# A change to a kernel

A Trainium2 kernel in raw Bass. Each change is traced through the code before it is run; then its result is given, and at the end why.

## The inputs

From the reference program:

~~~python
kernel_name = 'mk_gps_d1_gnn_r8_83e2a5'
~~~

The reference program's inputs, by name, type and shape:

~~~text
x: float32 [12500, 256]
src: int32 [200000]
dst: int32 [200000]
edge_weight: float32 [200000]
L0_gnn_weight: float32 [256, 256]
L0_mix_Wq: float32 [256, 256]
L0_mix_bq: float32 [256]
L0_mix_Wk: float32 [256, 256]
L0_mix_bk: float32 [256]
L0_mix_Wv: float32 [256, 256]
L0_mix_bv: float32 [256]
L0_mix_Wo: float32 [256, 256]
L0_mix_bo: float32 [256]
L0_mix_W1: float32 [256, 1024]
L0_mix_b1: float32 [1024]
L0_mix_W2: float32 [1024, 256]
L0_mix_b2: float32 [256]
L0_mix_ln1_g: float32 [256]
L0_mix_ln1_b: float32 [256]
L0_mix_ln2_g: float32 [256]
L0_mix_ln2_b: float32 [256]
L0_ffn_sW1: float32 [256, 256]
L0_ffn_sb1: float32 [256]
L0_ffn_sW2: float32 [256, 128]
L0_ffn_sb2: float32 [128]
L0_ffn_sW3: float32 [128, 256]
L0_ffn_sb3: float32 [256]
L0_ffn_eW1: float32 [4, 256, 128]
L0_ffn_eb1: float32 [4, 128]
L0_ffn_eW2: float32 [4, 128, 64]
L0_ffn_eb2: float32 [4, 64]
L0_ffn_eW3: float32 [4, 64, 256]
L0_ffn_eb3: float32 [4, 256]
L0_ffn_gW: float32 [256, 4]
L0_ffn_gb: float32 [4]
~~~

## The kernel

This version passes the check below. Parts that the changes do not touch are left out, as marked.

~~~python
from contextlib import ExitStack
import concourse.bass as bass
from concourse import mybir
ALU = mybir.AluOpType
ACT = mybir.ActivationFunctionType
AX = mybir.AxisListType
F32, BF16, I32 = mybir.dt.float32, mybir.dt.bfloat16, mybir.dt.int32
N, D, E = 12500, 256, 200000
T = 125
NT = N // T
P = 128
H2 = D // P
# ... lines 13 to 16 left out
FC = FF // P
# ... lines 18 to 20 left out
SC = COLS // STREAMS
BODY = 4
TURNS = NT // BODY
RANKS = SC // (2 * TURNS)
HALF = RANKS // 2
BATCH = HALF * STREAMS
CH = 16
GROUPS = -(-((E + NT * (P - 1)) // P) // (2 * CH)) * 2
CHUNKS = GROUPS * CH
CPP = 16
CPART = CHUNKS // CPP
GROUP = CH * P
SLOTS = (GROUPS + 2) * GROUP
# ... lines 34 to 40 stand in the diff
        self.engine, self.sem, self.base, self.n = engine, sem, base, 0
    def issue(self, instruction):
        self.n += 1
        instruction.then_inc(self.sem, 1)
    def settle(self):
        self.engine.wait_ge(self.sem, self.base + self.n)
    def then(self, instruction):
        self.issue(instruction)
        self.settle()
def build(nc, x, src, dst, edge_weight, Wg, Wq, bq, Wk, bk, Wv, bv, Wo, bo, W1, b1, W2, b2, g1, be1, g2, be2,
          sW1, sb1, sW2, sb2, sW3, sb3, eW1, eb1, eW2, eb2, eW3, eb3, gW, gb, out):
    ctx = ExitStack()
    with ctx:
        def sb(name, shape, dt=F32):
            return ctx.enter_context(nc.sbuf_tensor(name, shape, dt))
        def sem(name):
            return ctx.enter_context(nc.semaphore(name))
        def sems(name, n):
            return [sem(f"{name}{i}") for i in range(n)]
        banks = [ctx.enter_context(nc.psum_tensor(f"bank{i}", [P, 512], F32)) for i in range(8)]
        support_d = nc.dram_tensor("support_rows", [N, D], F32, kind="Internal").ap()
        xn_d = nc.dram_tensor("xn_rows", [N, D], F32, kind="Internal").ap()
        q_d = nc.dram_tensor("q_phi", [NT, P, H2 * T], F32, kind="Internal").ap()
        table_d = nc.dram_tensor("edge_table", [SLOTS, RW], F32, kind="Internal").ap()
        binof_d = nc.dram_tensor("chunk_offsets", [CHUNKS], I32, kind="Internal").ap()
        wg = sb("wg", [P, H2, D])
        wq, wk, wv, wo = (sb(n, [P, H2, D]) for n in ("wq", "wk", "wv", "wo"))
# ... lines 68 to 76 left out
        bqc, b1c = sb("bqc", [P, H2]), sb("b1c", [P, FC])
        sb1c, sb2c = sb("sb1c", [P, H2]), sb("sb2c", [P, 1])
        eb1c, eb2c = sb("eb1c", [P, NE]), sb("eb2c", [EH2, NE])
        rows = {n: sb(n, [T, D]) for n in ("bkr", "bvr", "bor", "g1r", "be1r", "b2r", "g2r", "be2r", "sb3r")}
        gbr = sb("gbr", [T, NE])
        ident = sb("ident", [P, P])
        iota_n = sb("iota_n", [P, T])
        ones_b = sb("ones_b", [T, P], BF16)
        before = sb("before", [T, T], BF16)
# ... lines 86 to 93 left out
        acc = sb("acc", [T, NT, D])
# ... lines 95 to 98 left out
        acc_flat = acc[:, :, :].rearrange("p a b -> p (a b)")
        top = [0]
        def carve(shape, dt=F32, memory=work):
            words = 1
            for s in shape[1:]:
                words *= s
            words = words if dt != BF16 else -(-words // 2)
            a = memory[0:shape[0], top[0]:top[0] + words]
            top[0] += words
            assert top[0] <= memory.shape[1], top[0]
            if dt != F32:
                a = a.bitcast(dt)
            if len(shape) > 2:
                names = "abcd"[:len(shape) - 1]
                a = a.rearrange(f"p ({' '.join(names)}) -> p {' '.join(names)}",
                                **{k: s for k, s in zip(names, shape[1:])})
            return a
        src_i, dst_i = (carve([T, COLS], I32, acc_flat) for _ in range(2))
        wgt, grp, srcf = (carve([T, COLS], F32, acc_flat) for _ in range(3))
        iota_i = carve([T, P], I32, acc_flat)
        zeros = carve([GROUPS + 2, ZEROS], F32, acc_flat)
        hist = carve([T, STREAMS, NT], F32, acc_flat)
        total, chunks_f, nothing, first, cum, ended = (carve([T, NT], F32, acc_flat) for _ in range(6))
        chunks_i = carve([T, NT], I32, acc_flat)
        chunk_i, bin_i = (carve([CPART, CPP], I32, acc_flat) for _ in range(2))
        chunk_f, bin_f = (carve([CPART, CPP], F32, acc_flat) for _ in range(2))
# ... lines 125 to 130 left out
        slot_i, slot_t = carve([T, BATCH], I32), carve([T, BATCH], I32)
        addr = [carve([T, BATCH], I32) for _ in range(2)]
        ring = [carve([T, BATCH, RW]) for _ in range(2)]
        ln, ln2 = carve([T, 16]), carve([T, 16])
        spread_top = top[0]
        qT = [carve([P, H2 * T]) for _ in range(BODY)]
        xr = [carve([T, D]) for _ in range(BODY)]
        xo = [carve([T, D]) for _ in range(BODY)]
        zr = carve([T, H2, HPH])
        at = carve([T, D])
        atT, x1T = carve([P, H2 * T]), carve([P, H2 * T])
        r1 = carve([T, D])
        x1 = [carve([T, D]) for _ in range(2)]
# ... lines 144 to 154 stand in the diff
        onehot = [carve([P, 2, T]) for _ in range(AHEAD)]
        recs = [carve([P, CH, RW]) for _ in range(2)]
        gidx = [carve([P, CH], I32) for _ in range(2)]
        binof = carve([1, CHUNKS], I32)
        top[0] = 0
        yn, res = ([carve([T, D]) for _ in range(2)] for _ in range(2))
        yT = carve([P, H2 * T])
        s1T, e1T = carve([P, H2, T]), carve([P, NE, T])
        s2T, e2T = carve([P, T]), carve([EH2 + 1, NE, T])
        lne = carve([T, 16])
        logit, soft, chosen, rank4 = (carve([T, NE]) for _ in range(4))
        beats, ties = carve([T, NE, NE]), carve([T, NE, NE])
        gstat = carve([T, 4])
        gwt = [carve([T, NE]) for _ in range(2)]
        gate = sem("gate")
        loads, made, pool_step, edges_in = sem("loads"), sem("made"), sem("pool_step"), sem("edges_in")
        dve_step, hist_hot, hist_mm = sem("dve_step"), sem("hist_hot"), sem("hist_mm")
        base_made, bins_out, bins_in = sem("base_made"), sem("bins_out"), sem("bins_in")
        hot_made, rank_ps, rank_read, rank_next = sem("hot_made"), sem("rank_ps"), sem("rank_read"), sem("rank_next")
# ... lines 174 to 184 stand in the diff
        at_ps, at_made, atT_ps, atT_made, wo_ps, r1_made, x1_made, x1T_ps, x1T_made, h_ps, h_made, ff_ps, ff_read = (
            sem(n) for n in ("at_ps", "at_made", "atT_ps", "atT_made", "wo_ps", "r1_made", "x1_made", "x1T_ps",
                             "x1T_made", "h_ps", "h_made", "ff_ps", "ff_read"))
        var1_made, std1_made, var2_made, std2_made = (sem(n) for n in ("var1_made", "std1_made", "var2_made", "std2_made"))
        recs_in, landed = sems("recs_in", 2), sems("landed", 8)
        recs_used, gidx_made, onehot_made, pair_ps, acc_step = (sem(n) for n in (
            "recs_used", "gidx_made", "onehot_made", "pair_ps", "acc_step"))
        e_step, yn_made, yT_ps, yT_made, l1_ps, l1_made, l2_ps, l2_made, l3_ps, l3_read, gate_read, res_made = (
            sem(n) for n in ("e_step", "yn_made", "yT_ps", "yT_made", "l1_ps", "l1_made", "l2_ps", "l2_made",
                             "l3_ps", "l3_read", "gate_read", "res_made"))
        var_made, rstd_made = sem("var_made"), sem("rstd_made")
        gexp_go, gexp_made = sem("gexp_go"), sem("gexp_made")
        out_stored = sems("out_stored", 2)
        def moments(steps, dve, source, stats):
# ... lines 199 to 213 stand in the diff
        blocks = [(w[:, :, :], d.rearrange("(h p) n -> p h n", p=P)) for w, d in
                  ((wg, Wg), (wq, Wq), (wk, Wk), (wv, Wv), (wo, Wo), (w1, W1), (w2, W2), (sw1, sW1), (sw2, sW2), (gw, gW))]
        blocks += [(sw3[:, :], sW3), (ew2[:, :, :], eW2.rearrange("e p n -> p e n")),
                   (ew3[0:EH2, :, :], eW3.rearrange("e p n -> p e n")),
                   (ew3[EH2:EH2 + 1, :, :], eb3.rearrange("(a e) n -> a e n", a=1))]
        blocks += [(ew1[:, :, e, :], eW1[e].rearrange("(h p) n -> p h n", p=P)) for e in range(NE)]
        broadcasts = [(rows[n][:, :], d.partition_broadcast(T)) for n, d in
                      (("bkr", bk), ("bvr", bv), ("bor", bo), ("g1r", g1), ("be1r", be1), ("b2r", b2), ("g2r", g2),
                       ("be2r", be2), ("sb3r", sb3))] + [(gbr[:, :], gb.partition_broadcast(T))]
        n_loads = len(columns) + len(blocks) + len(broadcasts)
        with nc.Block() as block:
            @block.sync
            def _(sp):
                for a, d in ((src_i, src), (dst_i, dst), (wgt, edge_weight)):
                    sp.dma_start(a, d.rearrange("(p c) -> p c", p=T)).then_inc(edges_in, 16)
                for a, d in blocks + broadcasts:
                    sp.dma_start(a, d).then_inc(loads, 16)
# ... lines 231 to 238 stand in the diff
                sp.wait_ge(loads, 16 * n_loads)
                sp.wait_ge(base_made, 1)
                sp.dma_start(binof_d.rearrange("(p c) -> p c", p=CPART), bin_i).then_inc(bins_out, 16)
                sp.wait_ge(bins_out, 16)
            @block.gpsimd
            def _(pool):
                pool.iota(iota_i, pattern=[[1, P]], base=0, channel_multiplier=0).then_inc(made, 1)
                pool.iota(chunk_i, pattern=[[1, CPP]], base=0, channel_multiplier=CPP).then_inc(made, 1)
                pool.iota(iota_n[:, :], pattern=[[1, T]], base=0, channel_multiplier=0,
                          allow_small_or_imprecise_dtypes=True).then_inc(pool_step, 1)
                pool.memset(zeros, 0.0).then_inc(made, 1)
                pool.memset(kvb[:, :, :], 0.0).then_inc(made, 1)
                pool.memset(ident[:, :], 0.0).then_inc(pool_step, 1)
# ... lines 252 to 255 left out
                pool.memset(eps[:, 0:1], LN_EPS).then_inc(pool_step, 1)
                pool.memset(eps[:, 1:2], -0.5).then_inc(pool_step, 1)
                pool.wait_ge(pool_step, 8)
                pool.affine_select(out=ident[:, :], in_=ident[:, :], compare_op=ALU.not_equal, fill=1.0, base=0,
# ... lines 260 to 275 left out
            def _(dve):
                s = Steps(dve, dve_step)
# ... lines 278 to 280 left out
                s.then(dve.tensor_scalar(grp, srcf, -float(T // 2), 1.0 / T, ALU.add, ALU.mult))
                s.then(dve.tensor_scalar(grp, grp, MAGIC, None, ALU.add))
                s.then(dve.tensor_scalar(grp, grp, -MAGIC, None, ALU.add))
# ... lines 284 to 287 left out
                with dve.Fori(0, SC // 2) as i:
                    for h in range(2):
                        dve.wait_ge(hist_mm, 2 * i + h + 1)
                        dve.tensor_tensor(hot[h], groups[:, :, bass.ds(2 * i + h, 1)].to_broadcast([T, STREAMS, NT]),
# ... lines 292 to 295 left out
                s.then(dve.tensor_reduce(total, hist.rearrange("p k b -> p b k"), AX.X, ALU.add))
                s.then(dve.tensor_scalar(chunks_i, total, float(P - 1), None, ALU.add))
                s.then(dve.tensor_scalar(chunks_i, chunks_i, 7, None, ALU.logical_shift_right))
                s.then(dve.tensor_copy(chunks_f, chunks_i))
                s.then(dve.memset(nothing, 0.0))
                s.then(dve.tensor_tensor_scan(cum, chunks_f, nothing, 0.0, ALU.add, ALU.add))
                s.then(dve.tensor_tensor(first, cum, chunks_f, ALU.subtract))
                s.then(dve.tensor_scalar(base[:, 0, :], first, float(P), None, ALU.mult))
                for k in range(1, STREAMS):
                    s.then(dve.tensor_tensor(base[:, k, :], base[:, k - 1, :], hist[:, k - 1, :], ALU.add))
                s.then(dve.tensor_copy(chunk_f, chunk_i))
                for q in range(CPP):
                    s.then(dve.tensor_scalar(ended[0:CPART], cum[0:CPART], chunk_f[:, q:q + 1], None, ALU.is_le))
                    s.then(dve.tensor_reduce(bin_f[:, q:q + 1], ended[0:CPART], AX.X, ALU.add))
                s.then(dve.tensor_scalar(bin_f, bin_f, float(NT - 1), float(D), ALU.min, ALU.mult))
                dve.tensor_copy(bin_i, bin_f).then_inc(base_made, 1)
                s.then(dve.tensor_scalar(grp, grp, -float(T), None, ALU.mult))
                s.then(dve.tensor_tensor(rec[:, :, 1], srcf, grp, ALU.add))
# ... lines 314 to 316 left out
            def _(pe):
                counts = banks[7][:, 0:STREAMS * NT]
                pe.sem_inc(hist_mm, 2)
                pe.wait_ge(pool_step, 12)
                pe.wait_ge(hist_hot, 1)
                pe.matmul(counts, zero_b[:, :], hot[0].rearrange("p k b -> p (k b)"), start=True, stop=False,
                          skip_group_check=True)
                with pe.Fori(0, SC // 2) as i:
                    for h in range(2):
                        pe.wait_ge(hist_hot, 2 * i + h + 1)
                        pe.matmul(counts, ones_b[:, :], hot[h].rearrange("p k b -> p (k b)"), start=False, stop=False,
                                  skip_group_check=True).then_inc(hist_mm, 1)
# ... lines 329 to 331 left out
        def rank_hot(dve, r, h):
            dve.wait_ge(rank_next, r + 1)
            dve.tensor_tensor(hot[h], groups[:, :, bass.ds(r, 1)].to_broadcast([T, STREAMS, NT]),
                              iota_b[:, :].unsqueeze(1).to_broadcast([T, STREAMS, NT]), ALU.is_equal).then_inc(hot_made, 1)
        def rank_product(dve, r, u):
            dve.wait_ge(rank_ps, r + 1)
            dve.tensor_tensor(prod, ranks.rearrange("p (k b) -> p k b", k=STREAMS), hot[u % 2],
                              ALU.mult).then_inc(rank_read, 1)
        def rank_reduce(dve, r, u):
            dve.wait_ge(rank_read, r + 1)
            dve.tensor_reduce(slot_f[:, u * STREAMS:(u + 1) * STREAMS], prod, AX.X, ALU.add).then_inc(rank_step, 1)
        def rank_before(pe, r, h):
            pe.wait_ge(hot_made, r + 1)
            pe.matmul(ranks, before[:, :], hot[h].rearrange("p k b -> p (k b)"), start=False, stop=False,
                      skip_group_check=True).then_inc(rank_ps, 1)
        def rank_advance(pe, r, h):
            pe.wait_ge(rank_read, r + 1)
            pe.matmul(ranks, upto[:, :], hot[h].rearrange("p k b -> p (k b)"), start=False, stop=False,
                      skip_group_check=True).then_inc(rank_next, 1)
        def addresses(dve, turn, b, s):
            dve.wait_ge(rank_step, RANKS * turn + HALF * (b + 1))
# ... lines 353 to 355 left out
            s.then(dve.tensor_scalar(slot_i, slot_i, 7, CH - 1, ALU.logical_shift_right, ALU.bitwise_and))
            dve.wait_ge(scattered[b], 16 * BATCH * turn + 16)
            dve.tensor_tensor(addr[b], slot_i, slot_t, ALU.bitwise_or).then_inc(addr_made, 1)
        def ring_records(act, turn, b):
            act.wait_ge(scattered[b], 16 * BATCH * turn + 16)
            act.sem_inc(gate, 1)
            act.copy(ring[b].rearrange("p (u k) w -> p k u w", u=HALF),
                     records[:, :, bass.ds(RANKS * turn + HALF * b, HALF), :]).then_inc(ring_made, 1)
        def scatter(pool, turn, b):
            pool.wait_ge(addr_made, 2 * turn + b + 1)
            pool.wait_ge(ring_made, 2 * turn + b + 1)
            pool.sem_inc(pool_go, 1)
            for c in range(BATCH):
                pool.indirect_dma_start(table_d, bass.IndirectOffsetOnAxis(addr[b][:, c:c + 1], 0), ring[b][:, c, :],
                                        None).then_inc(scattered[b], 16)
        kv_sum = [banks[1][:, 0:P + 1], banks[2][:, 0:P + 1]]
# ... lines 372 to 381 stand in the diff
                    for b in range(2):
# ... lines 383 to 494 stand in the diff
                        q = slice(h * DH, (h + 1) * DH)
                        dve.tensor_copy(kvb[q, f, q], kv_sum[f][q, q]).then_inc(kvb_made, 1)
                        dve.tensor_copy(kvb[q, f, P + h:P + h + 1], kv_sum[f][q, P:P + 1]).then_inc(kvb_made, 1)
        with nc.Block() as block:
            @block.sync
            def _(sp):
                def load(i, j):
                    t = BODY * i + j
                    sp.wait_ge(mix_used, t + 1)
                    sp.dma_start(qT[j], q_d[bass.ds(t, 1)].rearrange("t p c -> (t p) c")).then_inc(mix_in[j], 16)
                    sp.dma_start(xr[j], xn_d[bass.ds(t * T, T), :]).then_inc(mix_in[j], 16)
                    sp.dma_start(xo[j], x[bass.ds(t * T, T), :]).then_inc(mix_in[j], 16)
                with sp.Fori(0, TURNS) as i:
                    for j in range(BODY):
                        load(i, j)
            @block.gpsimd
            def _(pool):
                with pool.Fori(TURNS, 2 * TURNS) as i:
                    for b in range(2):
                        scatter(pool, i, b)
                for b in range(2):
                    pool.wait_ge(scattered[b], 16 * BATCH * 2 * TURNS + 16)
            attn = banks[1][0:T, 0:H2 * KVW]
            @block.tensor
            def _(pe):
# ... lines 520 to 525 left out
                def turn_attention(t):
                    pe.wait_ge(at_made, t + 1)
                    for f in range(H2):
                        mm = pe.transpose(banks[2][:, f * T:(f + 1) * T], at[:, f * P:(f + 1) * P], ident[0:T, 0:T])
# ... lines 530 to 536 left out
                def turn_x1(t, j):
                    pe.wait_ge(x1_made, t + 1)
                    for f in range(H2):
                        mm = pe.transpose(banks[4][:, f * T:(f + 1) * T], x1[j % 2][:, f * P:(f + 1) * P],
                                          ident[0:T, 0:T])
# ... lines 542 to 549 left out
                def narrow(t):
                    pe.wait_ge(h_made, t + 1)
                    pe.wait_ge(ff_read, t + 1)
# ... lines 553 to 555 left out
                def turn(i, last=False):
                    for j in range(BODY):
                        t, r = BODY * i + j, RANKS * (i + TURNS) + 2 * j
                        front = not (last and j == BODY - 1)
                        n = (i, j + 1) if j < BODY - 1 else (i + 1, 0)
                        rank_before(pe, r, 0)
                        if front:
                            attend(*n)
                        pe.wait_ge(x1T_made, t + 1)
                        widen(t, range(0, 4))
                        if front:
                            turn_attention(t + 1)
                        widen(t, range(4, 6))
                        if front:
                            project(t + 1)
                        rank_advance(pe, r, 0)
                        widen(t, range(6, 8))
                        rank_before(pe, r + 1, 1)
                        narrow(t)
                        rank_advance(pe, r + 1, 1)
                        if front:
                            turn_x1(t + 1, j + 1)
# ... lines 578 to 582 left out
                with pe.Fori(0, TURNS - 1) as i:
                    turn(i)
                turn(TURNS - 1, last=True)
            @block.scalar
            def _(act):
                def copies(t):
                    act.wait_ge(atT_ps, t + 1)
                    act.copy(atT, banks[2][:, 0:H2 * T]).then_inc(atT_made, 1)
                def hidden(t, c):
                    act.wait_ge(h_ps, 2 * t + c + 1)
                    for m in range(c * FC // 2, (c + 1) * FC // 2):
                        mm = act.activation(hT[:, m, :], banks[5 + c][:, m % 4 * T:(m % 4 + 1) * T], ACT.Relu,
                                            bias=b1c[:, m:m + 1])
                    if c:
                        mm.then_inc(h_made, 1)
                def x1_copy(t):
                    act.wait_ge(x1T_ps, t + 1)
                    act.copy(x1T, banks[4][:, 0:H2 * T]).then_inc(x1T_made, 1)
                def turn(i, first=False, last=False):
                    for j in range(BODY):
                        t = BODY * i + j
                        front = not (last and j == BODY - 1)
                        if j % 2 == 0:
                            ring_records(act, i + TURNS, j // 2)
                        if not (first and j == 0):
                            deviation(t - 1, var2_made, std2_made, ln2)
                        hidden(t, 0)
                        if front:
                            copies(t + 1)
                        hidden(t, 1)
                        if front:
                            deviation(t + 1, var1_made, std1_made, ln)
                            x1_copy(t + 1)
                def deviation(t, variance, made, stats):
                    act.wait_ge(variance, t + 1)
                    act.activation(stats[:, 9:10], stats[:, 7:8], ACT.Sqrt, bias=eps[:, 0:1]).then_inc(made, 1)
                copies(0)
                deviation(0, var1_made, std1_made, ln)
                x1_copy(0)
                turn(0, first=True)
                with act.Fori(1, TURNS - 1) as i:
                    turn(i)
                turn(TURNS - 1, last=True)
                deviation(NT - 1, var2_made, std2_made, ln2)
            @block.vector
            def _(dve):
                def normalise(b, i, j):
                    t = BODY * i + j
                    dve.wait_ge(at_ps, t + 1)
                    halves = attn.rearrange("p (f c) -> p f c", f=H2)
                    b.then(dve.tensor_scalar(zr, halves[:, :, P:KVW], 1e-6, None, ALU.add))
                    b.then(dve.reciprocal(zr, zr))
                    for f in range(H2):
                        mm = dve.tensor_tensor(at[:, f * P:(f + 1) * P].rearrange("p (h e) -> p h e", h=HPH),
                                               halves[:, f, 0:P].rearrange("p (h e) -> p h e", h=HPH),
                                               zr[:, f, :].unsqueeze(2).to_broadcast([T, HPH, DH]), ALU.mult)
                    mm.then_inc(at_made, 1)
                def first_norm(b, i, j, between=None):
# ... lines 641 to 645 left out
                    dve.sem_inc(var1_made, 1)
# ... lines 647 to 653 left out
                    dve.sem_inc(x1_made, 1)
                def second_moments(b, t, j):
# ... lines 656 to 659 left out
                    dve.tensor_tensor(r2, banks[7][0:T, 0:D], x1[j % 2], ALU.add).then_inc(ff_read, 1)
                    dve.wait_ge(ff_read, t + 2)
                    moments(b, dve, r2, ln2)
                    dve.sem_inc(var2_made, 1)
                def second_norm(b, t, j):
# ... lines 665 to 669 left out
                    dve.sem_inc(mix_used, 1)
                def turn(i, first=False, last=False):
                    b = Steps(dve, b_step, B_FRONT + B_STEPS * i - (0 if first else B_BACK))
                    for j in range(BODY):
                        t, r = BODY * i + j, RANKS * (i + TURNS) + 2 * j
                        front = not (last and j == BODY - 1)
                        back = not (first and j == 0)
                        n = (i, j + 1) if j < BODY - 1 else (i + 1, 0)
                        rank_hot(dve, r, 0)
                        if back:
                            second_moments(b, t - 1, (j - 1) % BODY)
                        if front:
                            normalise(b, *n)
                        rank_product(dve, r, 2 * j % HALF)
                        if front:
                            b.issue(dve.tensor_tensor(xr[n[1]], xr[n[1]], rows["bor"][:, :], ALU.add))
                        rank_reduce(dve, r, 2 * j % HALF)
                        if back:
                            second_norm(b, t - 1, (j - 1) % BODY)
                        rank_hot(dve, r + 1, 1)
                        if front:
                            first_norm(b, *n, between=lambda: rank_product(dve, r + 1, 2 * j % HALF + 1))
                        else:
                            rank_product(dve, r + 1, 2 * j % HALF + 1)
                        rank_reduce(dve, r + 1, 2 * j % HALF + 1)
                        if j % 2:
                            addresses(dve, i + TURNS, j // 2, b)
                    assert last or b.n == B_STEPS - B_BACK * first, b.n
                    return b
# ... lines 699 to 710 left out
        with nc.Block() as block:
            @block.sync
            def _(sp):
                sp.dma_start(binof, binof_d.rearrange("(a c) -> a c", a=1)).then_inc(bins_in, 16)
                table_groups = table_d.rearrange("(g p c) w -> g p (c w)", p=P, c=CH)
                def load(g, h):
                    sp.dma_start(recs[h].rearrange("p c w -> p (c w)"),
                                 table_groups[bass.ds(g, 1)].rearrange("g p c -> (g p) c")).then_inc(recs_in[h], 16)
                load(0, 0)
                load(1, 1)
                with sp.Fori(0, GROUPS // 2) as i:
                    for h in range(2):
                        sp.wait_ge(recs_used, 2 * i + h + 1)
                        load(2 * i + h + 2, h)
                for h in range(2):
                    sp.wait_ge(recs_in[h], 16 * (GROUPS // 2 + 1))
            @block.gpsimd
            def _(pool):
                with pool.Fori(0, GROUPS // 2) as i:
                    for h in range(2):
                        for q in range(4):
# ... lines 732 to 734 left out
                            pool.sem_inc(pool_go, 1)
# ... lines 736 to 754 left out
            def _(dve):
# ... lines 756 to 767 left out
                with dve.Fori(0, GROUPS // 2) as i:
                    for h in range(2):
# ... lines 770 to 774 left out
                        for p in range(PAIRS):
                            if p == PAIRS - 2:
                                dve.wait_ge(onehot_made, PAIRS * (g + 1))
                                dve.sem_inc(recs_used, 1)
                            dve.wait_ge(pair_ps, PAIRS * (g + 2) + p + 1)
                            for c in range(2):
                                a = acc_flat[:, bass.ds(columns[2 * p + c], D)]
                                dve.wait_ge(acc_step, CH * g + 2 * p + c + 8)
                                dve.tensor_tensor(a, products[p % AHEAD][:, c * D:(c + 1) * D], a, ALU.add).then_inc(acc_step, 1)
# ... lines 784 to 787 left out
        with nc.Block() as block:
            @block.sync
            def _(sp):
                with sp.Fori(0, NT // 2) as i:
                    for h in range(2):
                        sp.wait_ge(res_made, 2 * i + h + 1)
                        sp.dma_start(out[bass.ds((2 * i + h) * T, T), :], res[h]).then_inc(out_stored[h], 16)
                for h in range(2):
                    sp.wait_ge(out_stored[h], 16 * (NT // 2) + 16)
# ... lines 797 to 856 left out
            def _(act):
                def copy_y(t):
                    act.wait_ge(yT_ps, t + 1)
                    act.copy(yT, banks[0][:, 0:H2 * T]).then_inc(yT_made, 1)
                def hidden(t):
# ... lines 862 to 868 left out
                    act.activation(soft, soft, ACT.Exp).then_inc(gexp_made, 1)
                    act.wait_ge(l2_ps, t + 1)
                    act.activation(s2T, banks[2][:, H2 * T:(H2 + 1) * T], ACT.Relu, bias=sb2c[:, 0:1])
                    for e in range(NE):
                        mm = act.activation(e2T[0:EH2, e, :], banks[4][0:EH2, e * T:(e + 1) * T], ACT.Relu,
                                            bias=eb2c[:, e:e + 1])
                    mm.then_inc(l2_made, 1)
                    act.wait_ge(gexp_go, 2 * t + 2)
                    act.activation(soft, soft, ACT.Exp).then_inc(gexp_made, 1)
# ... lines 878 to 886 left out
            def _(dve):
                def norm(e, t, h):
                    row = acc_flat[:, bass.ds(t * D, D)]
                    moments(e, dve, row, lne)
                    dve.tensor_scalar(lne[:, 9:10], lne[:, 7:8], LN_EPS, None, ALU.add).then_inc(var_made, 1)
                    dve.wait_ge(rstd_made, t + 1)
                    dve.tensor_scalar(yn[h], row, lne[:, 6:7], lne[:, 8:9], ALU.subtract, ALU.mult).then_inc(yn_made, 1)
                    dve.wait_ge(yn_made, t + 1)
                def route(e, t, h):
                    dve.wait_ge(l1_ps, t + 1)
                    dve.tensor_tensor(logit, banks[1][0:T, 0:NE], gbr[:, :], ALU.add).then_inc(gate_read, 1)
                    dve.wait_ge(gate_read, t + 2)
                    e.then(dve.tensor_reduce(gstat[:, 0:1], logit, AX.X, ALU.max))
                    dve.tensor_scalar(soft, logit, gstat[:, 0:1], None, ALU.subtract).then_inc(gexp_go, 1)
# ... lines 901 to 913 left out
                    dve.tensor_scalar(soft, logit, gstat[:, 0:1], None, ALU.subtract).then_inc(gexp_go, 1)
# ... lines 915 to 919 left out
                def combine(e, t, h, use):
# ... lines 921 to 927 left out
                    dve.sem_inc(l3_read, 1)
                    dve.sem_inc(res_made, 1)
# ... lines 930 to 970 left out
~~~

## The check

Each version is built for the chip and then run in the instruction-level simulator with its race detector on. The run must end, and the outputs must be finite and agree with the reference within bounds. A version can fail by a data race, a semaphore race, a deadlock, NaN or inf, wrong values, a read of memory that it has not written, or a refusal by the build. The simulator fills memory that was never written with NaN and refuses most reads of bytes that still belong to an earlier tile.

## Change 1, to the kernel above

~~~diff
--- before.py
+++ after.py
@@ -34,7 +34,7 @@
 assert RANKS * 2 * TURNS == SC and SC * STREAMS == COLS and COLS * T == E and CPP * CPART == CHUNKS and CPART <= T
 ZEROS = GROUP * RW // 2
 LN_EPS = 1e-5
-A_STEPS, B_STEPS, B_FRONT, B_BACK, E_STEPS, E_FRONT = 68, 80, 10, 8, 46, 20
+A_STEPS, A_FRONT, B_STEPS, B_FRONT, B_BACK, E_STEPS, E_FRONT = 31, 23, 80, 10, 8, 46, 20
 KVW = P + HPH
 class Steps:
     def __init__(self, engine, sem, base=0):
@@ -144,11 +144,15 @@
         r2 = carve([T, D])
         hT = carve([P, FC, T])
         top[0] = spread_top
-        xnT, qb, qe = (carve([P, H2 * T]) for _ in range(3))
+        qe, qr = (carve([P, H2 * T]) for _ in range(2))
+        xnT = [carve([P, H2 * T]) for _ in range(2)]
         qphi = [carve([P, H2 * T]) for _ in range(2)]
         top[0] = 0
-        xt, xn, sup = ([carve([T, D], F32, acc_flat) for _ in range(2)] for _ in range(3))
-        kb, ke, kphi = (carve([T, D], F32, acc_flat) for _ in range(3))
+        xt, xn = ([carve([T, D], F32, acc_flat) for _ in range(BODY)] for _ in range(2))
+        sup = [carve([T, D], F32, acc_flat) for _ in range(2)]
+        stats6, mean_var = carve([T, 6], F32, acc_flat), carve([T, BODY, 2], F32, acc_flat)
+        var4, rstd4, t4 = (carve([T, BODY], F32, acc_flat) for _ in range(3))
+        kb, ke, kr, kphi = (carve([T, D], F32, acc_flat) for _ in range(4))
         vt = carve([T, H2, P + 1], F32, acc_flat)
         top[0] = 0
         rowbuf = [[carve([P, D]) for _ in range(CH)] for _ in range(2)]
@@ -174,11 +178,12 @@
         rank_step, addr_made, ring_made, pool_go = sem("rank_step"), sem("addr_made"), sem("ring_made"), sem("pool_go")
         scattered = sems("scattered", 2)
         x_in = sems("x_in", BODY)
-        x_used, a_step, xn_made, xT_ps, xnT_made = (sem(n) for n in ("x_used", "a_step", "xn_made", "xT_ps", "xnT_made"))
-        sup_ps, kv_ps, q_ps, sup_read, kv_read, qb_made = (sem(n) for n in (
-            "sup_ps", "kv_ps", "q_ps", "sup_read", "kv_read", "qb_made"))
-        km_made, ke_made, qm_made, qe_made, kphi_made, qphi_made, kv_added = (sem(n) for n in (
-            "km_made", "ke_made", "qm_made", "qe_made", "kphi_made", "qphi_made", "kv_added"))
+        a_step, xn_made, xT_ps, xnT_made = (sem(n) for n in ("a_step", "xn_made", "xT_ps", "xnT_made"))
+        sup_ps, kv_ps, q_ps, sup_read, kv_read = (sem(n) for n in (
+            "sup_ps", "kv_ps", "q_ps", "sup_read", "kv_read"))
+        kb_made, ke_made, qe_made, kphi_made, qphi_made, kv_added = (sem(n) for n in (
+            "kb_made", "ke_made", "qe_made", "kphi_made", "qphi_made", "kv_added"))
+        xn_stored = sems("xn_stored", BODY)
         stored = sems("stored", BODY)
         mix_in = sems("mix_in", BODY)
         sums_open, kvb_made, mix_used, b_step = sem("sums_open"), sem("kvb_made"), sem("mix_used"), sem("b_step")
@@ -199,15 +204,6 @@
             steps.then(dve.bn_stats(stats[:, 0:6], source))
             dve.sem_inc(gate, 1)
             steps.then(dve.bn_aggr(stats[:, 6:8], stats[:, 0:6]))
-        def rsqrt_newton(steps, dve, stats):
-            value, y, t = stats[:, 9:10], stats[:, 8:9], stats[:, 10:11]
-            steps.then(dve.tensor_scalar(value, stats[:, 7:8], LN_EPS, None, ALU.add))
-            steps.then(dve.tensor_scalar(t.bitcast(I32), value.bitcast(I32), 1, None, ALU.logical_shift_right))
-            steps.then(dve.tensor_scalar(y.bitcast(I32), t.bitcast(I32), -1.0, float(0x5F3759DF), ALU.mult, ALU.add))
-            for _ in range(3):
-                steps.then(dve.scalar_tensor_tensor(t, y, value, y, ALU.mult, ALU.mult))
-                steps.then(dve.tensor_scalar(t, t, -0.5, 1.5, ALU.mult, ALU.add))
-                steps.then(dve.tensor_tensor(y, y, t, ALU.mult))
         columns = [(bqc[:, :], bq.rearrange("(h p) -> p h", p=P)), (b1c[:, :], b1.rearrange("(h p) -> p h", p=P)),
                    (sb1c[:, :], sb1.rearrange("(h p) -> p h", p=P)), (sb2c[:, :], sb2.rearrange("(h p) -> p h", p=P)),
                    (eb1c[:, :], eb1.rearrange("e p -> p e")), (eb2c[:, :], eb2.rearrange("e p -> p e"))]
@@ -231,8 +227,8 @@
                 with nc.allow_non_contiguous_dma(reason="bias columns, once"):
                     for a, d in columns:
                         sp.dma_start(a, d).then_inc(loads, 16)
-                for s, n in ((rank_next, 2), (x_used, 2), (sup_read, 1), (kv_read, 1), (kv_added, 1),
-                             (stored[2], 48), (stored[3], 48), (mix_used, BODY), (ff_read, 1),
+                for s, n in ((rank_next, 2), (kphi_made, 1), (qphi_made, 1), (sup_read, 1), (kv_read, 1), (kv_added, 1),
+                             (stored[2], 32), (stored[3], 32), (mix_used, BODY), (ff_read, 1),
                              (pair_ps, 2 * PAIRS), (acc_step, 2 * AHEAD), (l3_read, 1), (gate_read, 1),
                              (out_stored[0], 16), (out_stored[1], 16)):
                     sp.sem_inc(s, n)
@@ -372,10 +368,26 @@
         with nc.Block() as block:
             @block.sync
             def _(sp):
-                with sp.Fori(0, TURNS) as i:
+                def turn(i, last=False):
                     for j in range(BODY):
-                        sp.wait_ge(x_used, BODY * i + j + 1)
-                        sp.dma_start(xt[j % 2], x[bass.ds((BODY * i + j) * T, T), :]).then_inc(x_in[j], 16)
+                        sp.wait_ge(xn_made, BODY * i + j + 1)
+                        sp.dma_start(xn_d[bass.ds((BODY * i + j) * T, T), :], xn[j]).then_inc(xn_stored[j], 16)
+                        if not last:
+                            sp.dma_start(xt[j], x[bass.ds((BODY * i + BODY + j) * T, T), :]).then_inc(x_in[j], 16)
+                    for j in range(BODY):
+                        t = BODY * i + j
+                        sp.wait_ge(sup_read, t + 2)
+                        sp.dma_start(support_d[bass.ds(t * T, T), :], sup[j % 2]).then_inc(stored[j], 16)
+                        sp.wait_ge(qphi_made, t + 2)
+                        sp.dma_start(q_d[bass.ds(t, 1)].rearrange("t p c -> (t p) c"), qphi[j % 2]).then_inc(stored[j], 16)
+                for j in range(BODY):
+                    sp.dma_start(xt[j], x[j * T:(j + 1) * T, :]).then_inc(x_in[j], 16)
+                with sp.Fori(0, TURNS - 1) as i:
+                    turn(i)
+                turn(TURNS - 1, last=True)
+                for j in range(BODY):
+                    sp.wait_ge(stored[j], 32 * (TURNS + (j >= 2)))
+                    sp.wait_ge(xn_stored[j], 16 * TURNS)
             @block.gpsimd
             def _(pool):
                 with pool.Fori(0, TURNS) as i:
@@ -383,112 +395,149 @@
                         scatter(pool, i, b)
             @block.tensor
             def _(pe):
+                def turn_x(t, j):
+                    pe.wait_ge(xn_made, t + 1)
+                    for f in range(H2):
+                        mm = pe.transpose(banks[3][:, f * T:(f + 1) * T], xn[j][:, f * P:(f + 1) * P], ident[0:T, 0:T])
+                    mm.then_inc(xT_ps, 1)
+                def turn(i, last=False):
+                    for j in range(BODY):
+                        t, r = BODY * i + j, RANKS * i + 2 * j
+                        rows_T = [xnT[j % 2][:, f * T:(f + 1) * T] for f in range(H2)]
+                        rank_before(pe, r, 0)
+                        pe.wait_ge(xnT_made, t + 1)
+                        pe.wait_ge(kv_read, t + 1)
+                        for n, w in enumerate((wk, wv)):
+                            for f in range(H2):
+                                mm = pe.matmul(banks[5][0:T, n * D:(n + 1) * D], rows_T[f], w[:, f, :], start=f == 0,
+                                               stop=f == H2 - 1)
+                        mm.then_inc(kv_ps, 1)
+                        for m in range(H2):
+                            for f in range(H2):
+                                mm = pe.matmul(banks[6][:, m * T:(m + 1) * T], wq[:, f, m * P:(m + 1) * P], rows_T[f],
+                                               start=f == 0, stop=f == H2 - 1)
+                        mm.then_inc(q_ps, 1)
+                        if j < BODY - 1:
+                            turn_x(t + 1, j + 1)
+                        pe.wait_ge(sup_read, t + 1)
+                        for f in range(H2):
+                            mm = pe.matmul(banks[4][0:T, 0:D], rows_T[f], wg[:, f, :], start=f == 0, stop=f == H2 - 1)
+                        mm.then_inc(sup_ps, 1)
+                        rank_advance(pe, r, 0)
+                        rank_before(pe, r + 1, 1)
+                        pe.wait_ge(kphi_made, t + 2)
+                        for f in range(H2):
+                            mm = pe.matmul(kv_sum[f], kphi[:, f * P:(f + 1) * P], vt[:, f, :], start=False, stop=False,
+                                           skip_group_check=True)
+                        mm.then_inc(kv_added, 1)
+                        if not last and j == BODY - 1:
+                            turn_x(t + 1, 0)
+                        rank_advance(pe, r + 1, 1)
                 pe.matmul(ranks, ones_f[0:1, 0:T], base[0:1, :, :].rearrange("p k b -> p (k b)"), start=True,
                           stop=False, skip_group_check=True)
                 for f in range(H2):
                     mm = pe.matmul(kv_sum[f], zero_b[:, :], hot[0].rearrange("p k b -> p (k b)")[:, 0:P + 1],
                                    start=True, stop=False, skip_group_check=True)
                 mm.then_inc(sums_open, 1)
-                with pe.Fori(0, TURNS) as i:
-                    for j in range(BODY):
-                        t, r = BODY * i + j, RANKS * i + 2 * j
-                        rank_before(pe, r, 0)
-                        pe.wait_ge(xn_made, t + 1)
-                        for f in range(H2):
-                            mm = pe.transpose(banks[3][:, f * T:(f + 1) * T], xn[j % 2][:, f * P:(f + 1) * P],
-                                              ident[0:T, 0:T])
-                        mm.then_inc(xT_ps, 1)
-                        rank_advance(pe, r, 0)
-                        pe.wait_ge(xnT_made, t + 1)
-                        pe.wait_ge(kv_read, t + 1)
-                        pe.wait_ge(sup_read, t + 1)
-                        for n, w in enumerate((wk, wv)):
-                            for f in range(H2):
-                                mm = pe.matmul(banks[5][0:T, n * D:(n + 1) * D], xnT[:, f * T:(f + 1) * T], w[:, f, :],
-                                               start=f == 0, stop=f == H2 - 1)
-                        mm.then_inc(kv_ps, 1)
-                        for m in range(H2):
-                            for f in range(H2):
-                                mm = pe.matmul(banks[6][:, m * T:(m + 1) * T], wq[:, f, m * P:(m + 1) * P],
-                                               xnT[:, f * T:(f + 1) * T], start=f == 0, stop=f == H2 - 1)
-                        mm.then_inc(q_ps, 1)
-                        for f in range(H2):
-                            mm = pe.matmul(banks[4][0:T, 0:D], xnT[:, f * T:(f + 1) * T], wg[:, f, :], start=f == 0,
-                                           stop=f == H2 - 1)
-                        mm.then_inc(sup_ps, 1)
-                        rank_before(pe, r + 1, 1)
-                        pe.wait_ge(kphi_made, t + 1)
-                        for f in range(H2):
-                            mm = pe.matmul(kv_sum[f], kphi[:, f * P:(f + 1) * P], vt[:, f, :], start=False, stop=False,
-                                           skip_group_check=True)
-                        mm.then_inc(kv_added, 1)
-                        rank_advance(pe, r + 1, 1)
+                turn_x(0, 0)
+                with pe.Fori(0, TURNS - 1) as i:
+                    turn(i)
+                turn(TURNS - 1, last=True)
             @block.scalar
             def _(act):
-                with act.Fori(0, TURNS) as i:
+                def copy_x(t, j):
+                    act.wait_ge(xT_ps, t + 1)
+                    act.copy(xnT[j % 2], banks[3][:, 0:H2 * T]).then_inc(xnT_made, 1)
+                def turn(i, last=False):
                     for j in range(BODY):
                         t = BODY * i + j
+                        act.wait_ge(kb_made, t + 1)
+                        act.wait_ge(kphi_made, t + 1)
+                        act.activation(ke, kb, ACT.Exp)
+                        act.activation(kr, kb, ACT.Relu).then_inc(ke_made, 1)
+                        act.wait_ge(q_ps, t + 1)
+                        act.wait_ge(qphi_made, t + 1)
+                        for m in range(H2):
+                            act.activation(qe[:, m * T:(m + 1) * T], banks[6][:, m * T:(m + 1) * T], ACT.Exp,
+                                           bias=bqc[:, m:m + 1])
+                        for m in range(H2):
+                            mm = act.activation(qr[:, m * T:(m + 1) * T], banks[6][:, m * T:(m + 1) * T], ACT.Relu,
+                                                bias=bqc[:, m:m + 1])
+                        mm.then_inc(qe_made, 1)
+                        if j < BODY - 1:
+                            copy_x(t + 1, j + 1)
+                        act.wait_ge(stored[(j + 2) % BODY], 32 * i + 32)
+                        act.wait_ge(sup_ps, t + 1)
+                        act.copy(sup[j % 2], banks[4][0:T, 0:D]).then_inc(sup_read, 1)
                         if j % 2 == 0:
                             ring_records(act, i, j // 2)
-                        act.wait_ge(xT_ps, t + 1)
-                        act.copy(xnT, banks[3][:, 0:H2 * T]).then_inc(xnT_made, 1)
-                        act.wait_ge(km_made, t + 1)
-                        act.activation(ke, ke, ACT.Exp).then_inc(ke_made, 1)
-                        act.wait_ge(q_ps, t + 1)
-                        for m in range(H2):
-                            mm = act.activation(qb[:, m * T:(m + 1) * T], banks[6][:, m * T:(m + 1) * T], ACT.Identity,
-                                                bias=bqc[:, m:m + 1])
-                        mm.then_inc(qb_made, 1)
-                        act.wait_ge(stored[(j + 2) % BODY], 48 * i + 48)
-                        act.wait_ge(sup_ps, t + 1)
-                        act.copy(sup[j % 2], banks[4][0:T, 0:D]).then_inc(sup_read, 1)
-                        act.wait_ge(qm_made, t + 1)
-                        act.activation(qe, qe, ACT.Exp).then_inc(qe_made, 1)
-                        act.wait_ge(sup_read, t + 2)
-                        act.dma_start(support_d[bass.ds(t * T, T), :], sup[j % 2]).then_inc(stored[j], 16)
-                        act.dma_start(xn_d[bass.ds(t * T, T), :], xn[j % 2]).then_inc(stored[j], 16)
-                        act.wait_ge(qphi_made, t + 1)
-                        act.dma_start(q_d[bass.ds(t, 1)].rearrange("t p c -> (t p) c"), qphi[j % 2]).then_inc(stored[j], 16)
-                for j in range(BODY):
-                    act.wait_ge(stored[j], 48 * (TURNS + (j >= 2)))
+                        if not last and j == BODY - 1:
+                            copy_x(t + 1, 0)
+                copy_x(0, 0)
+                with act.Fori(0, TURNS - 1) as i:
+                    turn(i)
+                turn(TURNS - 1, last=True)
             @block.vector
             def _(dve):
-                dve.memset(vt[:, :, P:P + 1], 1.0)
-                dve.wait_ge(sums_open, 1)
-                with dve.Fori(0, TURNS) as i:
-                    a = Steps(dve, a_step, A_STEPS * i)
+                def row_moments(a, i, j):
+                    dve.wait_ge(x_in[j], 16 * i + 16)
+                    a.then(dve.bn_stats(stats6, xt[j]))
+                    dve.sem_inc(gate, 1)
+                    a.issue(dve.bn_aggr(mean_var[:, j, :], stats6))
+                def normalise_rows(a, i):
+                    a.settle()
+                    a.then(dve.tensor_scalar(var4, mean_var[:, :, 1], LN_EPS, None, ALU.add))
+                    a.then(dve.tensor_scalar(t4.bitcast(I32), var4.bitcast(I32), 1, None, ALU.logical_shift_right))
+                    a.then(dve.tensor_scalar(rstd4.bitcast(I32), t4.bitcast(I32), -1.0, float(0x5F3759DF), ALU.mult,
+                                             ALU.add))
+                    for _ in range(3):
+                        a.then(dve.tensor_tensor(t4, rstd4, rstd4, ALU.mult))
+                        a.then(dve.tensor_tensor(t4, t4, var4, ALU.mult))
+                        a.then(dve.tensor_scalar(t4, t4, -0.5, 1.5, ALU.mult, ALU.add))
+                        a.then(dve.tensor_tensor(rstd4, rstd4, t4, ALU.mult))
+                    for j in range(BODY):
+                        dve.wait_ge(xn_stored[j], 16 * i + 16)
+                        dve.tensor_scalar(xn[j], xt[j], mean_var[:, j, 0:1], rstd4[:, j:j + 1], ALU.subtract,
+                                          ALU.mult).then_inc(xn_made, 1)
+                def turn(i, last=False):
+                    a = Steps(dve, a_step, A_FRONT + A_STEPS * i)
                     for j in range(BODY):
                         t, r = BODY * i + j, RANKS * i + 2 * j
                         rank_hot(dve, r, 0)
-                        dve.wait_ge(x_in[j], 16 * i + 16)
-                        moments(a, dve, xt[j % 2], ln)
-                        rsqrt_newton(a, dve, ln)
-                        dve.wait_ge(stored[(j + 2) % BODY], 48 * i + 48)
-                        dve.tensor_scalar(xn[j % 2], xt[j % 2], ln[:, 6:7], ln[:, 8:9], ALU.subtract,
-                                          ALU.mult).then_inc(xn_made, 1)
-                        dve.wait_ge(xn_made, t + 1)
-                        dve.sem_inc(x_used, 1)
+                        dve.wait_ge(kv_ps, t + 1)
+                        dve.tensor_tensor(kb, banks[5][0:T, 0:D], rows["bkr"][:, :], ALU.add).then_inc(kb_made, 1)
+                        dve.wait_ge(kv_added, t + 1)
+                        dve.tensor_tensor(vt[:, :, 0:P], banks[5][0:T, D:2 * D].rearrange("p (f c) -> p f c", f=H2),
+                                          rows["bvr"][:, :].rearrange("p (f c) -> p f c", f=H2), ALU.add).then_inc(kv_read, 1)
                         rank_product(dve, r, 2 * j % HALF)
+                        if not last:
+                            row_moments(a, i + 1, j)
                         rank_reduce(dve, r, 2 * j % HALF)
                         rank_hot(dve, r + 1, 1)
-                        dve.wait_ge(kv_ps, t + 1)
-                        dve.wait_ge(kv_added, t + 1)
-                        a.then(dve.tensor_tensor(kb, banks[5][0:T, 0:D], rows["bkr"][:, :], ALU.add))
-                        dve.tensor_scalar(ke, kb, 0.0, None, ALU.min).then_inc(km_made, 1)
-                        dve.tensor_tensor(vt[:, :, 0:P], banks[5][0:T, D:2 * D].rearrange("p (f c) -> p f c", f=H2),
-                                          rows["bvr"][:, :].rearrange("p (f c) -> p f c", f=H2), ALU.add).then_inc(kv_read, 1)
                         dve.wait_ge(ke_made, t + 1)
                         dve.wait_ge(kv_read, t + 2)
-                        dve.scalar_tensor_tensor(kphi, kb, 0.0, ke, ALU.max, ALU.add).then_inc(kphi_made, 1)
-                        dve.wait_ge(qb_made, t + 1)
-                        dve.tensor_scalar(qe, qb, 0.0, None, ALU.min).then_inc(qm_made, 1)
+                        dve.scalar_tensor_tensor(kphi, ke, 1.0, kr, ALU.min, ALU.add).then_inc(kphi_made, 1)
+                        dve.wait_ge(qe_made, t + 1)
+                        dve.wait_ge(stored[(j + 2) % BODY], 32 * i + 32)
+                        dve.scalar_tensor_tensor(qphi[j % 2], qe, 1.0, qr, ALU.min, ALU.add).then_inc(qphi_made, 1)
+                        if not last and j == BODY - 1:
+                            dve.wait_ge(xT_ps, t + 1)
+                            normalise_rows(a, i + 1)
                         rank_product(dve, r + 1, 2 * j % HALF + 1)
                         rank_reduce(dve, r + 1, 2 * j % HALF + 1)
-                        dve.wait_ge(qe_made, t + 1)
-                        dve.scalar_tensor_tensor(qphi[j % 2], qb, 0.0, qe, ALU.max, ALU.add).then_inc(qphi_made, 1)
                         if j % 2:
                             addresses(dve, i, j // 2, a)
-                    assert a.n == A_STEPS, a.n
+                    assert last or a.n == A_STEPS, a.n
+                dve.memset(vt[:, :, P:P + 1], 1.0)
+                dve.wait_ge(sums_open, 1)
+                a = Steps(dve, a_step)
+                for j in range(BODY):
+                    row_moments(a, 0, j)
+                normalise_rows(a, 0)
+                assert a.n == A_FRONT, a.n
+                with dve.Fori(0, TURNS - 1) as i:
+                    turn(i)
+                turn(TURNS - 1, last=True)
                 dve.wait_ge(kv_added, NT + 1)
                 for f in range(H2):
                     for h in range(HPH):
~~~

### Trace

1. Hunks in order.
 - Constants: A_STEPS goes from 68 to 31, and A_FRONT = 23 is new.
 - Carves: `qe, qr`, two `xnT`, four `xt` and `xn`, `stats6`, `mean_var`, `var4`, `rstd4`, `t4`, `kr`; `qb` is gone.
 - Semaphores: `x_used`, `km_made`, `qm_made`, `qb_made` go; `kb_made` and `xn_stored` (four) come.
 - `rsqrt_newton` is removed.
 - Seeds: `kphi_made` 1 and `qphi_made` 1 are added, `x_used` is dropped, `stored[2]` and `stored[3]` become 32.
 - Second block: sync takes over the stores; tensor gains `turn_x`, using bank 3; scalar computes Exp and Relu; vector normalises four rows at once.

2. Step counts. `row_moments` does one `then` and one `issue`, so 2; four of them make 8. `normalise_rows` does 3 + 3*4 = 15. The front is 23, which equals A_FRONT. Old A_STEPS: four times (2 + 12 + 1) = 60, leaving 8 for two `addresses` calls, 4 each. New turn: 8 + 15 + 8 = 31. Both asserts hold. The last turn starts at 23 + 31*24 and only runs `addresses`; its assert is skipped by `last`.

3. acc_flat space. The carves are 2048 + 512 + 6 + 8 + 12 + 1024 + 258 = 3868 words against 100*256 = 25600. There is ample room. The work tile's size lies in omitted lines.

4. x loads. Sync first issues `xt[j]` for j = 0..3, each adding 16 to `x_in[j]`. `row_moments(a, 0, j)` waits `16 * i + 16` = 16, which is met. In turn i the reload of `xt[j]` follows `sp.wait_ge(xn_made, BODY * i + j + 1)`, and that increment belongs to the last reader of `xt[j]`. Turn 0 raises `x_in[j]` to 32, and `row_moments(a, 1, j)` waits 32. The last turn loads nothing and takes no moments. These counts agree.

5. Can the first `normalise_rows` run? It is called as `normalise_rows(a, 0)` before the vector engine's loop. After the 15 arithmetic steps it reaches `dve.wait_ge(xn_stored[j], 16 * i + 16)`. With i = 0 and j = 0 this is a wait for `xn_stored[0]` >= 16.

6. Who raises `xn_stored[0]`? The name is new in this diff, so no unchanged line, omitted or printed, can refer to it. The printed increment is `sp.dma_start(xn_d[...], xn[j]).then_inc(xn_stored[j], 16)`. The seed list, printed whole in the diff, is `rank_next`, `kphi_made`, `qphi_made`, `sup_read`, `kv_read`, `kv_added`, `stored[2]`, `stored[3]`, `mix_used`, `ff_read`, `pair_ps`, `acc_step`, `l3_read`, `gate_read` and the two `out_stored`. It holds no `xn_stored`. The value at the wait is therefore 0.

7. Can that store run first? It sits behind `sp.wait_ge(xn_made, BODY * i + j + 1)`, which for i = 0, j = 0 needs `xn_made` >= 1. The sole increment of `xn_made` is on the `dve.tensor_scalar(xn[j], ...)` directly after the wait of step 5. Vector waits for sync's store, and sync waits for vector's write. Neither can move.

8. Could the seed be intended elsewhere, with the wait matching a count from 16? The end check is `sp.wait_ge(xn_stored[j], 16 * TURNS)` = 400. One store per turn over 25 turns gives exactly 25 * 16 = 400, so the ending counts from 0. The seeded `stored[2]` and `stored[3]` have `TURNS + (j >= 2)` in their end wait, and `xn_stored` has no such extra term. Even past the first call, `normalise_rows(a, 1)` would need 32 where turn 0's store has brought the count to 16 only. The wait is one store ahead throughout.

9. The other engines at that moment. Tensor opens the sums and then `turn_x(0, 0)` waits `xn_made` >= 1. Scalar's `copy_x(0, 0)` waits `xT_ps` >= 1, which tensor never gives. GpSimd's `scatter` waits `addr_made`, which the vector engine gives only inside `turn`. No engine holds an action that could raise `xn_stored[0]`.

10. Remaining places: `stats6`. In the front, `bn_stats` for row 1 is issued without settling row 0's `bn_aggr`, a write after a read on one engine. The Trainium skill's VectorE page says the next op does not start until the pipe empties, while warning that this does not protect a read after a write. The reading of `stats6` itself is covered by `a.then` on `bn_stats`, and `normalise_rows` opens with `a.settle()` for `mean_var`.

11. Remaining places: key and query features. The identity holds: max(k, 0) + min(exp(k), 1) equals max(k, 0) + exp(min(k, 0)). `ke` and `kr` are rewritten after `kphi_made` >= t + 1, with seed 1, so after t - 1's `kphi`. Vector reads them after `ke_made` >= t + 1, whose increment is on the Relu, the later of two scalar instructions on a strict FIFO. `qe` and `qr` follow the same form with `qphi_made` and `qe_made`. `kb` for t + 1 is written after vector passed `ke_made` for t.

12. Remaining places: rows and banks. `xnT[j % 2]` for t + 1 is written after scalar's wait on t - 1's `sup_ps`, which follows the K, V and Q products of that row on tensor. Bank 3 is rewritten after tensor waits `xnT_made` for the row it held. `xn` is overwritten after `xT_ps` >= t + 1 at j = 3, and the DMA reading it is what the `xn_stored` wait guards, at a threshold one store too high. For `sup`, t = 0 uses `stored[2]` >= 32, the seed; t = 2 uses `stored[0]` >= 32, its two stores. That accounting closes.

13. Weighing. One fault was found, and it is certain on every schedule: the first vector wait on `xn_stored[0]` needs a store that can only follow the instruction behind that wait. It is met before any feature, scatter or attention of the second block, so nothing in steps 10 to 12 can be reached earlier. The forecast is a hang at the start of the second block.

Verdict before the run: it deadlocks (chance of passing: 2 in 100).

### Result

The version failed with a data race.

~~~text
RaceCondition: Single-core race (core 0)
WRITE(acc) without proper synchronization with prior op READ(acc) which is DVE instruction #460, but this WRITE is only synchronized with DVE instructions through #459.
Prior Instruction I-1035 : DVE BNStatsAggregate out=[dt.float32@acc_set+2566:[[25600, 125], [1, 2]]] in=[dt.float32@acc_set+2560:[[25600, 125], [1, 6]]]  update:S[a_step]++1
Current Instruction I-1037 : DVE BNStats wait:S[x_in1]>=16 out=[dt.float32@acc_set+2560:[[25600, 125], [1, 6]]] in=[dt.float32@acc_set+256:[[25600, 125], [1, 256]]]  update:S[a_step]++1
~~~

## Trying a fix

The prior READ, DVE instruction #460 (I-1035), is row 0's `bn_aggr` of `stats6`: xt and xn take 2048 words and sup 512, so `stats6` starts at 2560. I-1037 is row 1's `bn_stats`, reading xt[1] at 256 and overwriting `stats6` after a wait on `x_in1` alone, ordered only through #459. Step 10 saw this pair but cleared it. The added line `a.issue(dve.bn_aggr(...))` set it off. The aggregate's completion must be waited for; `then` gives that in the front and in every turn, without a new count. Steps 5 to 8 also hold: `xn_stored[0]` starts at 0 against a wait for 16, a hang that the race preceded. Each `xn_stored` needs a seed of 16, and the end wait one 16 more.

~~~diff
--- before.py
+++ after.py
@@ -231,5 +231,6 @@
                              (stored[2], 32), (stored[3], 32), (mix_used, BODY), (ff_read, 1),
                              (pair_ps, 2 * PAIRS), (acc_step, 2 * AHEAD), (l3_read, 1), (gate_read, 1),
-                             (out_stored[0], 16), (out_stored[1], 16)):
+                             (out_stored[0], 16), (out_stored[1], 16), (xn_stored[0], 16), (xn_stored[1], 16),
+                             (xn_stored[2], 16), (xn_stored[3], 16)):
                     sp.sem_inc(s, n)
                 sp.wait_ge(loads, 16 * n_loads)
@@ -388,5 +389,5 @@
                 for j in range(BODY):
                     sp.wait_ge(stored[j], 32 * (TURNS + (j >= 2)))
-                    sp.wait_ge(xn_stored[j], 16 * TURNS)
+                    sp.wait_ge(xn_stored[j], 16 * TURNS + 16)
             @block.gpsimd
             def _(pool):
@@ -484,5 +485,5 @@
                     a.then(dve.bn_stats(stats6, xt[j]))
                     dve.sem_inc(gate, 1)
-                    a.issue(dve.bn_aggr(mean_var[:, j, :], stats6))
+                    a.then(dve.bn_aggr(mean_var[:, j, :], stats6))
                 def normalise_rows(a, i):
                     a.settle()
~~~

Waiting for each aggregate orders the next write of `stats6` and leaves the step counts at 23 and 31. With the seeds, set i waits for i stores plus 16: 16 at first, 32 after turn 0, and 416 at the end after 25 stores. `mean_var` is rewritten only after `x_in[j]`, whose reload follows `xn_made`. The remaining risk is a hazard on a left-out line or one that the early stop hid; the other printed handshakes close, so a pass is likely. Chance of passing: 85 in 100.

The patched version passed the check.

The run confirms that no race, hang or wrong value remains in the simulator; the patched version was not run on a chip. The three hunks ran together, so the seeds and the raised end wait are not proven alone. The patch cures the fault. It gives up the overlap that `issue` left between `bn_aggr` and the next vector instruction, in the turns too, and makes the `a.settle()` that opens `normalise_rows` redundant.

## Why change 1 failed

The deciding rule is the checker's, stated in its message: here the write of `stats6` by one vector instruction must be synchronized with its earlier read by another, even on one engine. Before the change `moments` used `steps.then` for both instructions, so every aggregate was awaited before the next row's statistics.

Whether a chip suffers from this pair is unclear. The Trainium skill's VectorE page says the next op waits for the pipe to empty, but also that a next op not held starts earlier; the stale results that it reports measured beside that statement are reads after writes.

The first wait on `xn_stored` has its own rule: a wait whose increments all lie behind the waiting instruction must already be met when it is reached. A seed does that, and then every later count on that semaphore must include it. The seed was not the only remedy, as the try's "needs" suggests: a wait for `16 * i` in `normalise_rows`, with the end wait left at `16 * TURNS`, keeps the same order without one.

The trace in hindsight. Step 10 went wrong. It found the exact pair, "`bn_stats` for row 1 is issued without settling row 0's `bn_aggr`, a write after a read on one engine", and let it go on the pipe-empty statement. It assumed that program order on the vector engine satisfies the race detector, and it left out the page's remark that an unheld op starts earlier.

Step 13 is also false. The four `row_moments(a, 0, j)` calls come before `normalise_rows(a, 0)`, so the pair in step 10 is reached before the `xn_stored` wait, not after it.

Steps 5 to 8 hold by the printed code, though no run reached that wait unseeded. The patched version seeds it. The counts recheck: 8 + 15 = 23, 8 + 15 + 8 = 31, and 3868 words.

To carry over. When a helper's last `then` becomes `issue` and the helper is called in a row over one scratch buffer, check that the next call's write comes after an explicit drain or a wait that the completion of the last read of that scratch must precede, even on the same engine. Not any wait will do: the wait on `x_in1` lay between the two instructions here and did not cover the aggregate. Place that pair in issue order before ranking it behind a later hang.
